# A change to a kernel

A Trainium2 kernel in raw Bass. Each change is traced through the code before it is run; then its result is given, and at the end why.

## The reference

~~~python
import numpy as np
import jax
import jax.numpy as jnp
def _softmax(x, axis=-1):
    return jax.nn.softmax(x, axis=axis)
def _gelu(x):
    return jax.nn.gelu(x, approximate=True)
def _silu(x):
    return jax.nn.silu(x)
def _sigmoid(x):
    return jax.nn.sigmoid(x)
def _layernorm(x, axis=-1, eps=1e-05):
    m = jnp.mean(x, axis=axis, keepdims=True)
    v = jnp.var(x, axis=axis, keepdims=True)
    return (x - m) / jnp.sqrt(v + eps)
def _scatter_add(tgt, idx, src, axis=0):
    return tgt.at[idx].add(src)
def _segment_sum(src, seg, n):
    return jax.ops.segment_sum(src, seg, n)
kernel_name = 'mk_gnn_resnorm_d1_gnn_r8_b59937'
def setup_inputs(seed: int=0):
    np.random.seed(seed)
    _w = jnp.asarray
    def _rec_inputs():
        import jax
        import jax.numpy as jnp
        _gk = jax.random.key(seed)
        x = 3.989e-05 + 0.1 * jax.random.normal(jax.random.fold_in(_gk, 1), (12500, 64), jnp.float32)
        _s = jax.random.randint(jax.random.fold_in(_gk, 2), (100000,), 0, 12500, jnp.int32)
        _d = jax.random.randint(jax.random.fold_in(_gk, 3), (100000,), 0, 12500, jnp.int32)
        _loop = jnp.arange(12500, dtype=jnp.int32)
        src = jnp.concatenate([_s, _d, _loop])
        dst = jnp.concatenate([_d, _s, _loop])
        _o = jnp.argsort(dst, stable=True)
        src = src[_o]
        dst = dst[_o]
        edge_type_64 = jax.random.randint(jax.random.fold_in(_gk, 12), (212500,), 0, 64, jnp.int32)
        return (x, src, dst, edge_type_64)
    x, src, dst, edge_type_64 = _rec_inputs()
    def _L0_gnn_setup():
        import jax, jax.numpy as jnp
        import numpy as np
        N_HOPS = 2
        NEG_SLOPE = 0.2
        def _hop(emb, head, tail, rel_e, W, N):
            a_input = jnp.concatenate([emb[head], emb[tail]], axis=-1)
            e = jnp.sum(a_input @ W * rel_e, axis=-1)
            e = jax.nn.leaky_relu(e, NEG_SLOPE)
            seg_max = jax.ops.segment_max(e, head, num_segments=N)
            ex = jnp.exp(e - seg_max[head])
            denom = jax.ops.segment_sum(ex, head, num_segments=N)
            alpha = ex / denom[head]
            agg = jax.ops.segment_sum(emb[tail] * alpha[:, None], head, num_segments=N)
            return agg + emb
        key = jax.random.key(seed)
        k1, k2, k3, k4, k5 = jax.random.split(key, 5)
        N, E, D, R = (12500, 200000, 64, 64)
        edge_index = jax.random.randint(k1, (2, E), 0, N, dtype=jnp.int64)
        edge_type = jax.random.randint(k2, (E,), 0, R, dtype=jnp.int64)
        entity_emb = jax.random.normal(k3, (N, D), dtype=jnp.float32) * 0.1
        relation_emb = jax.random.normal(k4, (R, D), dtype=jnp.float32) * 0.1
        W = jax.random.normal(k5, (2 * D, D), dtype=jnp.float32) * 0.1
        return {'edge_index': edge_index, 'edge_type': edge_type, 'entity_emb': entity_emb, 'relation_emb': relation_emb, 'W': W}
    _L0_gnn_all = _L0_gnn_setup()
    _L0_gnn_in = {k: v for k, v in _L0_gnn_all.items() if k in ('relation_emb', 'W')}
    del _L0_gnn_all
    return {'x': x, 'src': src, 'dst': dst, 'edge_type_64': edge_type_64, 'L0_gnn_relation_emb': _L0_gnn_in['relation_emb'], 'L0_gnn_W': _L0_gnn_in['W']}
def reference(x, src, dst, edge_type_64, L0_gnn_relation_emb, L0_gnn_W):
    import jax
    import jax.numpy as jnp
    def _L0_gnn_ref(edge_index, edge_type, entity_emb, relation_emb, W):
        import jax, jax.numpy as jnp
        import numpy as np
        N_HOPS = 2
        NEG_SLOPE = 0.2
        def _hop(emb, head, tail, rel_e, W, N):
            a_input = jnp.concatenate([emb[head], emb[tail]], axis=-1)
            e = jnp.sum(a_input @ W * rel_e, axis=-1)
            e = jax.nn.leaky_relu(e, NEG_SLOPE)
            seg_max = jax.ops.segment_max(e, head, num_segments=N)
            ex = jnp.exp(e - seg_max[head])
            denom = jax.ops.segment_sum(ex, head, num_segments=N)
            alpha = ex / denom[head]
            agg = jax.ops.segment_sum(emb[tail] * alpha[:, None], head, num_segments=N)
            return agg + emb
        head, tail = (edge_index[0], edge_index[1])
        N = entity_emb.shape[0]
        rel_e = relation_emb[edge_type]
        res = entity_emb
        emb = entity_emb
        for _ in range(N_HOPS):
            emb = _hop(emb, head, tail, rel_e, W, N)
            norm = jnp.maximum(jnp.linalg.norm(emb, axis=-1, keepdims=True), 1e-12)
            emb = emb / norm
            res = 0.5 * res + emb
        return res
    edge_index = jnp.stack([src, dst])
    x = _layernorm(x + _L0_gnn_ref(edge_index, edge_type_64, x, L0_gnn_relation_emb, L0_gnn_W), axis=-1)
    return x
_drawn_inputs = setup_inputs
def setup_inputs(seed=0):
    import zlib
    import numpy as np
    out = dict(_drawn_inputs(seed))
    spreads = {}
    factors = {'L0_gnn_relation_emb': 4.163, 'L0_gnn_W': 4.238}
    for name, (base, spread) in spreads.items():
        noise = np.random.default_rng([zlib.crc32(name.encode()), seed]).standard_normal(out[name].shape)
        drawn = base * np.exp(spread * noise) if base else spread * noise
        out[name] = jnp.asarray(drawn.astype(out[name].dtype))
    for name, factor in factors.items():
        out[name] = (out[name] * factor).astype(out[name].dtype)
    return out
~~~

## The kernel

This version passes the check below. Parts that the changes do not touch are left out, as marked.

~~~python
import concourse.bass as bass
from concourse import mybir
from contextlib import ExitStack
from itertools import count
def gnn_kernel(nc, x, src, dst, etype, rel, W, out):
    f32, i32, bf16, u16 = mybir.dt.float32, mybir.dt.int32, mybir.dt.bfloat16, mybir.dt.uint16
    ALU, ACT, AX = mybir.AluOpType, mybir.ActivationFunctionType, mybir.AxisListType
    L = 128
    N, D = x.shape
    E = src.shape[0]
    T = rel.shape[0]
    HOPS = 2
    NEG = -1.0e30
    V = D + 1
    NB = -(-(N + 1) // L)
    NP = NB * L
    WIDE = NP + L
    TOP = 14
    COLS = TOP * L
    RP, RC = 125, E // 125
    assert RP * RC == E and E + N <= L * COLS
    FC = COLS - RC
    assert L * FC <= N and N - L * FC <= RC
    KOFF = 128
    KMAX = N + 2 * KOFF
    CG = 32
    NGRP = -(-(E + N) // (L * CG))
    CHUNKS = NGRP * CG
    MW = 3 * L + 1
# ... lines 30 to 32 left out
    firsts = nc.dram_tensor("firsts", [COLS], f32, kind="Internal").ap()
    lasts = nc.dram_tensor("lasts", [COLS + 1], f32, kind="Internal").ap()
    links_d = nc.dram_tensor("links", [NGRP + 1, 2, CG], f32, kind="Internal").ap()
    first_ix = nc.dram_tensor("first_ix", [NGRP + 1, CG], i32, kind="Internal").ap()
    ctx = ExitStack()
    with ctx:
        def sem(name):
            return ctx.enter_context(nc.semaphore(name))
        def sb(scope, name, shape, dt=f32):
            return scope.enter_context(nc.sbuf_tensor(name, shape, dt))
        def pb(scope, name, shape, dt=f32):
            return scope.enter_context(nc.psum_tensor(name, shape, dt))
        def reached(step, k):
            return not isinstance(step, int) or step >= k
        class Count:
            def __init__(self, eng, s, start=0):
                self.eng, self.sem, self.n = eng, s, start
            def mark(self, ins):
                ins.then_inc(self.sem, 1)
                self.n += 1
                return self.n
            def need(self, value):
                self.eng.wait_ge(self.sem, value)
            def link(self, ins):
                self.need(self.mark(ins))
        ident = sb(ctx, "ident", [L, L])
        identb = sb(ctx, "identb", [L, L], bf16)
        ones = sb(ctx, "ones", [1, L])
        pcol = sb(ctx, "pcol", [L, 1])
        iota = sb(ctx, "iota", [L, L])
        tcol = sb(ctx, "tcol", [L, 1])
        wqp = sb(ctx, "wqp", [D, 2, T])
        v2 = sb(ctx, "v2", [2 * T, L], bf16)
        v2lo = sb(ctx, "v2lo", [2 * T, L], bf16)
        PT = sb(ctx, "PT", [2 * T, WIDE], bf16)
        PTlo = sb(ctx, "PTlo", [2 * T, WIDE], bf16)
        lessb = sb(ctx, "lessb", [L, L], bf16)
        ix = sb(ctx, "ix", [L, COLS], i32)
        offs = sb(ctx, "offs", [L, CHUNKS], bf16)
# ... lines 72 to 79 stand in the diff
            heads = sb(s0, "heads", [L, TOP, L])
            typi = sb(s0, "typi", [L, TOP * L], i32)
            typb = sb(s0, "typb", [L, TOP, L], bf16)
            headO = sb(s0, "headO", [L, COLS])
            chain = sb(s0, "chain", [NGRP + 1, 6, CG])
            chix = sb(s0, "chix", [NGRP + 1, CG], i32)
            none = sb(s0, "none", [1, 1])
            sgn = sb(s0, "sgn", [L, 16])
            shf = sb(s0, "shf", [L, 16])
            pbit = sb(s0, "pbit", [L, 4, 8], i32)
            pi = sb(s0, "pi", [L, 1], i32)
            raw = sb(s0, "raw", [L, 3, COLS], i32)
            hraw, traw, yraw = raw[:, 0, :], raw[:, 1, :], raw[:, 2, :]
            marks = sb(s0, "marks", [L, TOP, MW])
            xin = sb(s0, "xin", [L, NB, D])
            firstb = sb(s0, "firstb", [L, CHUNKS])
            eT = sb(s0, "eT", [D, 4 * L])
            w1 = sb(s0, "w1", [D, 3, D])
            wT = sb(s0, "wT", [D, 4, D])
            mid0 = sb(s0, "mid0", [T, 4 * L], bf16)
            onesq = sb(s0, "onesq", [L, L])
            psV = [pb(s0, f"psV{k}", [L, 8, L]) for k in range(2)]
            psK = [pb(s0, f"psK{k}", [L, 8, L], bf16) for k in range(2)]
            psE = pb(s0, "psE", [D, 4 * L])
            psP = pb(s0, "psP", [L, 4 * L])
            fill, const, edges, wloads, xloads, prep, zrow = (sem(n) for n in ("fill", "const", "edges", "wloads", "xloads", "prep", "zrow"))
            w_tr, w_ev, pt_tr, pt_ev, pt_mm, pt_out, pt_hi, pt_mid, prepb = (sem(n) for n in ("w_tr", "w_ev", "pt_tr", "pt_ev", "pt_mm", "pt_out", "pt_hi", "pt_mid", "prepb"))
            marked, ends_ok, typ_ok, ends_out, ends_in, chain_ok, first_in, metaw = (sem(n) for n in (
                "marked", "ends_ok", "typ_ok", "ends_out", "ends_in", "chain_ok", "first_in", "metaw"))
            k_rdy, v_rdy, k_tr, v_tr, k_ev, v_ev = (sem(n) for n in ("k_rdy", "v_rdy", "k_tr", "v_tr", "k_ev", "v_ev"))
            HALF = [(0, 8), (8, TOP)]
            PASSES = 2 * 11 + 1
            QB = -(-NB // 4)
            PASS_BUF, turns = [], 0
            for level in range(1, 19):
                turns += max(0, level - 14)
                if level >= 8:
                    PASS_BUF.append(turns % 2)
                    turns += min(level, 14) - 7
                    PASS_BUF.append(turns % 2)
                turns += min(level, 7)
            PASS_BUF.append(turns % 2)
            block = s0.enter_context(nc.Block())
            @block.sync
            def _(sp):
                sp.wait_ge(fill, 5)
                sp.dma_start(hraw[0:RP, 0:RC], src.rearrange("(p c) -> p c", c=RC)).then_inc(edges, 16)
                sp.dma_start(traw[0:RP, 0:RC], dst.rearrange("(p c) -> p c", c=RC)).then_inc(edges, 16)
                sp.dma_start(yraw[0:RP, 0:RC], etype.rearrange("(p c) -> p c", c=RC)).then_inc(edges, 16)
                sp.dma_start(w1[:, 0, :], W[D:2 * D, :]).then_inc(wloads, 16)
                sp.dma_start(w1[:, 1, :], W[0:D, :]).then_inc(wloads, 16)
                sp.dma_start(w1[0:T, 2, :], rel).then_inc(wloads, 16)
                sp.dma_start(xin[:, 0:NB - 1, :], x[0:(NB - 1) * L, :].rearrange("(b p) d -> p b d", p=L)).then_inc(xloads, 16)
                sp.dma_start(xin[0:N - (NB - 1) * L, NB - 1, :], x[(NB - 1) * L:N, :]).then_inc(xloads, 16)
# ... lines 134 to 148 left out
                sp.dma_start(marks_d.rearrange("(b p) w -> p b w", p=L), marks[:, :, :]).then_inc(metaw, 16)
# ... lines 150 to 154 left out
            def _(gp):
                nc.gpsimd.iota(hraw[:, 0:RC], pattern=[[1, RC]], base=L * FC - RP * RC, channel_multiplier=RC).then_inc(fill, 1)
                nc.gpsimd.iota(hraw[:, RC:COLS], pattern=[[1, FC]], base=0, channel_multiplier=FC).then_inc(fill, 1)
                nc.gpsimd.memset(traw[:, :], N).then_inc(fill, 1)
                nc.gpsimd.memset(yraw[:, :], 0).then_inc(fill, 1)
# ... lines 160 to 163 left out
                nc.gpsimd.affine_select(out=ident[:, :], in_=onesq[:, :], pattern=[[-1, L]], compare_op=ALU.is_equal,
                                        fill=0.0, base=0, channel_multiplier=1).then_inc(const, 1)
                nc.gpsimd.iota(pcol[:, :], pattern=[[0, 1]], base=0, channel_multiplier=1,
                               allow_small_or_imprecise_dtypes=True).then_inc(const, 1)
                nc.gpsimd.iota(iota[:, :], pattern=[[1, L]], base=0, channel_multiplier=0,
                               allow_small_or_imprecise_dtypes=True).then_inc(const, 1)
                nc.gpsimd.iota(pi[:, :], pattern=[[0, 1]], base=0, channel_multiplier=1).then_inc(const, 1)
            @block.tensor
            def _(pe):
                pe.wait_ge(const, 6)
                pe.wait_ge(wloads, 48)
                for k in range(3):
                    last = nc.tensor.transpose(psE[0:D, k * D:(k + 1) * D], w1[:, k, :], ident[0:D, 0:D])
                last.then_inc(w_tr, 1)
                pe.wait_ge(w_ev, 1)
                nc.tensor.matmul(psP[0:D, 0:T], wT[:, 1, :], wT[:, 2, :], start=True, stop=True).then_inc(w_tr, 1)
                pe.wait_ge(prepb, 1)
                def parts(n, w):
                    pe.wait_ge(pt_hi, n + 1)
                    nc.tensor.matmul(psP[:, 0:w], lessb[:, :], v2[:, 0:w] if n == 0 else PT[:, (n - 1) * 4 * L:(n - 1) * 4 * L + w],
                                     start=False, stop=True, skip_group_check=True).then_inc(pt_mm, 1)
                    pe.wait_ge(pt_mid, n + 1)
                    nc.tensor.matmul(psP[0:T, 0:w], lessb[0:T, 0:T], mid0[:, 0:w], start=False, stop=True, skip_group_check=True).then_inc(pt_mm, 1)
                pe.wait_ge(w_ev, 2)
                nc.tensor.matmul(psP[:, 0:D], wT[:, 2:4, :].rearrange("k a t -> k (a t)"), wT[:, 0, :], start=True, stop=True).then_inc(pt_mm, 1)
                parts(0, D)
                pe.wait_ge(xloads, 32)
                for q in range(QB):
                    n = min(4, NB - 4 * q)
                    if q:
                        pe.wait_ge(pt_ev, q)
                    for k in range(n):
                        last = nc.tensor.transpose(psE[0:D, k * L:(k + 1) * L], xin[:, 4 * q + k, :], ident[:, :])
                    last.then_inc(pt_tr, 1)
                    pe.wait_ge(pt_ev, q + 1)
                    pe.wait_ge(pt_out, q + 1)
                    nc.tensor.matmul(psP[:, 0:n * L], wqp[:, :, :].rearrange("d a t -> d (a t)"), eT[:, 0:n * L], start=True, stop=True).then_inc(pt_mm, 1)
                    parts(q + 1, n * L)
                pe.wait_ge(prep, 1)
                for n in range(PASSES):
                    for h, (b0, b1) in enumerate(HALF):
# ... lines 205 to 215 stand in the diff
                act.wait_ge(w_tr, 1)
                nc.scalar.copy(wT[:, 0:3, :].rearrange("p k c -> p (k c)"), psE[0:D, 0:3 * D])
                nc.scalar.copy(wT[:, 3, :], psE[0:D, 2 * D:3 * D]).then_inc(w_ev, 1)
                act.wait_ge(w_tr, 2)
                nc.scalar.copy(wqp[:, 0, :], psP[0:D, 0:T])
                nc.scalar.copy(wqp[:, 1, :], psP[0:D, 0:T]).then_inc(w_ev, 1)
                def parts(n, hi, lo, w):
                    act.wait_ge(pt_mm, 3 * n + 1)
                    nc.scalar.copy(hi, psP[:, 0:w]).then_inc(pt_hi, 1)
                    act.wait_ge(pt_mm, 3 * n + 2)
                    nc.scalar.copy(mid0[:, 0:w], psP[0:T, 0:w])
                    nc.scalar.copy(hi[T:2 * T], psP[T:2 * T, 0:w]).then_inc(pt_mid, 1)
                    act.wait_ge(pt_mm, 3 * n + 3)
                    nc.scalar.copy(lo, psP[0:T, 0:w]).then_inc(pt_out, 1)
                act.wait_ge(prepb, 1)
                parts(0, v2[:, 0:D], v2lo[0:T, 0:D], D)
                for q in range(QB):
                    n = min(4, NB - 4 * q)
                    act.wait_ge(pt_tr, q + 1)
                    nc.scalar.copy(eT[:, 0:n * L], psE[:, 0:n * L]).then_inc(pt_ev, 1)
                    parts(q + 1, PT[:, 4 * q * L:(4 * q + n) * L], PTlo[0:T, 4 * q * L:(4 * q + n) * L], n * L)
                for n in range(PASSES):
# ... lines 238 to 246 stand in the diff
                state = {"buf": 0, "pass": 0}
                kdone, vdone = [0, 0], [0, 0]
                dve.wait_ge(const, 6)
                nc.vector.tensor_copy(identb[:, :], ident[:, :])
                nc.vector.memset(PT[:, NP:WIDE], 0.0)
                nc.vector.memset(PTlo[0:T, NP:WIDE], 0.0)
                nc.vector.memset(PTlo[T:2 * T, :], 0.0)
                nc.vector.memset(v2[:, D:L], 0.0)
                nc.vector.memset(v2lo[:, :], 0.0)
                nc.vector.tensor_scalar(tcol[:, :], pcol[:, :], float(T), float(-T), ALU.is_ge, ALU.mult)
                at.link(nc.vector.tensor_scalar(lessb[:, :], ident[:, :], -1.0, None, ALU.mult))
                dve.sem_inc(prepb, 1)
                at.link(nc.vector.tensor_tensor(tcol[:, :], tcol[:, :], pcol[:, :], ALU.add))
                for j in range(8):
                    last = nc.vector.tensor_scalar(pbit[:, 0, j:j + 1], pi[:, :], j, None, ALU.logical_shift_right)
                at.link(last)
                at.link(nc.vector.tensor_scalar(pbit[:, 1, :], pbit[:, 0, :], 1, None, ALU.bitwise_and))
                at.link(nc.vector.tensor_copy(sgn[:, 8:16], pbit[:, 1, :]))
                nc.vector.tensor_tensor(sgn[:, 1:7], sgn[:, 8:14], sgn[:, 9:15], ALU.not_equal)
                nc.vector.tensor_copy(sgn[:, 0:1], sgn[:, 8:9])
                at.link(nc.vector.tensor_copy(sgn[:, 7:8], sgn[:, 14:15]))
                at.link(nc.vector.tensor_copy(shf[:, 0:8], sgn[:, 0:8]))
                nc.vector.tensor_scalar(sgn[:, 8:9], shf[:, 0:1], -1.0, 1.0, ALU.mult, ALU.add)
                at.link(nc.vector.tensor_scalar(sgn[:, 9:10], shf[:, 7:8], -1.0, 1.0, ALU.mult, ALU.add))
                at.link(nc.vector.tensor_scalar(shf[:, 0:10], sgn[:, 0:10], float(KMAX), None, ALU.mult))
# ... lines 272 to 289 stand in the diff
                    at.need(max(vdone[h] for h in halves))
                    for lo, hi, m, t in spots:
                        last = nc.vector.tensor_copy(t, lo(pay))
                    kept = at.mark(last)
                    for lo, hi, m, t in spots:
                        nc.vector.tensor_tensor(lo(b), lo(a), hi(a), ALU.min)
                    for r in rest:
                        nc.vector.tensor_copy(r(b), r(a))
                    at.need(kept)
                    for lo, hi, m, t in spots:
                        last = nc.vector.copy_predicated(lo(pay), m, hi(pay))
                    moved = at.mark(last)
                    for lo, hi, m, t in spots:
                        last = nc.vector.tensor_tensor(hi(b), lo(a), hi(a), ALU.max)
                    k = at.mark(last)
                    at.need(moved)
                    for lo, hi, m, t in spots:
                        last = nc.vector.copy_predicated(hi(pay), m, t)
                    v = at.mark(last)
                    for h in halves:
                        kdone[h], vdone[h] = k, v
# ... lines 311 to 331 stand in the diff
                    for view, s, o in views:
                        part = view(a).bitcast(u16)
                        last = nc.vector.tensor_scalar(part, part, s, o, ALU.mult, ALU.add)
                    k = at.mark(last)
                    for h in halves:
                        kdone[h] = k
# ... lines 338 to 357 stand in the diff
                    dve.sem_inc(v_rdy, 1)
                def take(h):
                    dve.wait_ge(k_ev, 2 * state["pass"] + h + 1)
                    dve.wait_ge(v_ev, 2 * state["pass"] + h + 1)
                def whole(pairs, rest=()):
                    compare(pairs, rest, (0, 1))
                    state["buf"] = 1 - state["buf"]
                def halves(make, first, after):
                    start = state["buf"]
                    for h, (b0, b1) in enumerate(HALF):
                        state["buf"] = start
                        if first:
                            take(h)
                        compare(make(b0, b1), (), (h,))
                        state["buf"] = 1 - start
                        if after:
                            after(h)
                    if first:
                        state["pass"] += 1
                def low_steps(n, flipped, after):
                    for bit in range(n - 1, -1, -1):
                        make = lambda b0, b1: [low_bit(bit, b0, b1)]
                        first, last = flipped and bit == n - 1, after is not None and bit == 0
                        if first or last:
                            halves(make, first, after if last else None)
                        else:
                            whole(make(0, TOP))
                for level in range(1, 19):
                    if level < 8:
                        turn(turned(level), (0, 1))
                    elif level >= 15:
                        turn(turned(level), (0, 1))
                        for bit in range(level - 15, 0, -1):
                            whole(*top_bit(bit))
                        halves(lambda b0, b1: top_bit(0, b0, b1)[0], False, hand)
                    if level >= 8:
                        low_steps(min(level, 14) - 7, True, hand)
                    def onward(h):
                        if 8 <= level + 1 <= 14:
                            turn(turned(level + 1, *HALF[h]), (h,))
                        hand(h)
# ... lines 399 to 413 stand in the diff
                nc.vector.tensor_scalar(marks[:, :, 2 * L + 1:3 * L], marks[:, :, 2 * L + 1:3 * L], NEG, None, ALU.mult).then_inc(marked, 1)
                nc.vector.memset(none[:, :], -1.0)
                for h in range(2):
                    take(h)
                nc.vector.tensor_scalar(headO[:, :], kO[:, :, :].rearrange("p b c -> p (b c)").bitcast(u16), float(-KOFF), None, ALU.add).then_inc(ends_ok, 1)
                at.link(nc.vector.tensor_copy(ix[:, :], payO[:, :, :].rearrange("p b c -> p (b c)")))
                at.link(nc.vector.tensor_scalar(ix[:, :], ix[:, :], T.bit_length() - 1, None, ALU.logical_shift_right))
                dve.wait_ge(ends_in, 48)
                nc.vector.tensor_copy(chix[:, :], chain[:, 0, :])
                nc.vector.tensor_tensor(chain[:, 3, :], chain[:, 0, :], chain[:, 1, :], ALU.is_equal)
                at.link(nc.vector.tensor_tensor(chain[:, 5, :], chain[:, 0, :], chain[:, 2, :], ALU.is_equal))
                at.link(nc.vector.tensor_tensor(chain[:, 4, :], chain[:, 3, :], chain[:, 5, :], ALU.mult))
                nc.vector.tensor_scalar(chain[:, 4:6, :], chain[:, 4:6, :], -1.0, -NEG, ALU.add, ALU.mult).then_inc(chain_ok, 1)
                dve.wait_ge(first_in, 16)
                at.link(nc.vector.tensor_tensor(offs[:, :], headO[:, 0:CHUNKS], firstb[:, :], ALU.subtract))
                dve_at["n"] = at.n
        bank = lambda scope, name, parts=L: pb(scope, name, [parts, 4 * L])
        gath = [[sem(f"gath{p}{j}") for j in range(4)] for p in range(2)]
        fpl, fdl, mtl, lkl = ([sem(f"{n}{p}") for p in range(2)] for n in ("fpl", "fdl", "mtl", "lkl"))
        tbl = [sem(f"tbl{p}") for p in range(2)]
        ix_ok, lr_ok, cst, acc0, oht_ok, x_ok, lg_ok, lt_ok, az_ok, row_ok, d_ok, col_ok, ae_ok, ar_ok, w_ok, ws_ok, sc_ok, y_ok, acc_ok = (sem(n) for n in (
            "ix_ok", "lr_ok", "cst", "acc0", "oht_ok", "x_ok", "lg_ok", "lt_ok", "az_ok", "row_ok", "d_ok", "col_ok", "ae_ok", "ar_ok", "w_ok", "ws_ok",
            "sc_ok", "y_ok", "acc_ok"))
        e_in = [sem(f"e_in{k}") for k in range(NB // 7)]
        n_tr, nrow, nsq, nsum, nroot, rooted, e_new, T_new, eT_new, m_new, m2_new, m3_new, hi_new, mid_new, p_new, tabw, n_out, y_out = (sem(n) for n in (
            "n_tr", "nrow", "nsq", "nsum", "nroot", "rooted", "e_new", "T_new", "eT_new", "m_new", "m2_new", "m3_new", "hi_new", "mid_new", "p_new", "tabw", "n_out", "y_out"))
        hop_n = sem("hop_n")
        sp_turns = sem("sp_turns")
        pe_turns, dve_turns, pool_turns = sem("pe_turns"), sem("dve_turns"), sem("pool_turns")
        hop_at = {"n": 0}
        G = sb(ctx, "G", [L, 2, CG, L + D])
        ixs = sb(ctx, "ixs", [L, 2, CG], i32)
        acc = sb(ctx, "acc", [V, WIDE])
        USES = [-(-NGRP // 2), NGRP // 2]
        PAIRS = (NGRP - 1) // 2
        assert NGRP % 2
        NG = 7
        NS = NB // NG
# ... lines 452 to 459 left out
        for hop in range(HOPS):
# ... lines 461 to 463 left out
            with ExitStack() as s2:
                wr = sb(s2, f"wr{hop}", [L, 2, CG // 2, V])
                oht = sb(s2, f"oht{hop}", [2 * T, 4, 8, L], bf16)
                tb = sb(s2, f"tb{hop}", [2 * T, 2, CG // 2 * L], bf16)
# ... lines 468 to 511 left out
                def _(sp):
                    sp.dma_start(tb[:, 0, :], types_lin[0:HL].partition_broadcast(2 * T)).then_inc(tbl[0], 16)
                    sp.dma_start(fp[0:1, 0, :], first_ix[0:1, :]).then_inc(fpl[0], 16)
                    def step(g, p, k, logits, sums):
# ... lines 516 to 520 left out
                        sp.dma_start(tb[:, 1, :], types_lin[bass.ds(g * 2 * HL + HL, HL)].partition_broadcast(2 * T)).then_inc(tbl[1], 16)
                        sp.wait_ge(oht_ok, O0 + 4 * g + 2)
                        sp.sem_inc(sp_turns, 1)
                        sp.dma_start(tb[:, 0, :], types_lin[bass.ds(g * 2 * HL + 2 * HL, HL)].partition_broadcast(2 * T)).then_inc(tbl[0], 16)
# ... lines 525 to 557 left out
                def _(pe):
# ... lines 559 to 573 left out
                    def step(g, p, k, logits, sums):
                        pq, q = 1 - p, g - 1
                        for u in range(CG):
# ... lines 577 to 590 left out
                            if u == 0:
# ... lines 592 to 594 left out
                                nc.tensor.transpose(psL[0:CG, 0:L], logit[:, pq, :], ident[:, :]).then_inc(lt_ok, 1)
                            if u == 4:
                                pe.wait_ge(az_ok, G0 + q + 1)
                                pe.sem_inc(pe_turns, 1)
                                nc.tensor.matmul(psL[0:1, L:L + CG], mx[:, 0:1], ident[0:CG, 0:CG], start=True, stop=True)
                                nc.tensor.matmul(psL[0:1, L + CG:L + 2 * CG], mx[:, L - 1:L], ident[0:CG, 0:CG], start=True, stop=True).then_inc(row_ok, 1)
# ... lines 601 to 604 left out
                            if u == 9:
# ... lines 606 to 608 left out
                                nc.tensor.transpose(psL[:, 256:256 + CG], arg[:, :], ident[0:CG, 0:CG]).then_inc(w_ok, 1)
# ... lines 610 to 616 left out
                def _(act):
                    nc.scalar.copy(psI[:, 0:L], iota[:, :]).then_inc(cst, 1)
                    def step(g, p, k, logits, sums):
# ... lines 620 to 630 left out
                        nc.scalar.copy(aS[:, pq, :], psL[0:V, 224:224 + CG]).then_inc(ws_ok, 1)
                        act.wait_ge(ws_ok, G0 + q + 1)
                        for v in range(CG):
                            h = v // 16
                            if v % 16 == 0:
                                if reached(g, 2):
                                    act.wait_ge(y_ok, C0 + CG * (q - 1) + 16 * (h + 1))
                                nc.scalar.copy(wr[:, h, :, D], wS[:, pq, 16 * h:16 * h + 16])
# ... lines 639 to 641 left out
                def _(dve):
# ... lines 643 to 647 left out
                    def step(g, p, k, logits, sums):
                        pq, q = 1 - p, g - 1
                        kq = k if p else k - 1
                        if sums:
                            dve.wait_ge(lg_ok, C0 + CG * g)
                            nc.vector.scalar_tensor_tensor(logit[:, pq, :], logit[:, pq, :], 0.2, logit[:, pq, :], ALU.mult, ALU.max).then_inc(lr_ok, 1)
                        if logits and (not hop or reached(g, 1)):
                            nc.vector.tensor_copy(ixs[:, 1 - p, :], ix[:, bass.ds(CG * g + CG, CG)]).then_inc(ix_ok, 1)
                        for u in range(CG):
                            if logits:
# ... lines 658 to 671 left out
                                nc.vector.tensor_tensor_reduce(junk[:, u % 8, :], psX[:, u % 8, 0:L + D], G[:, p, u, :], 1.0, 0.0,
                                                               ALU.mult, ALU.add, logit[:, p, u:u + 1]).then_inc(lg_ok, 1)
                            if not sums:
                                continue
                            if u == 1:
                                dve.wait_ge(lt_ok, G0 + q + 1)
                                dve.wait_ge(mtl[pq], 16 * (hop * USES[pq] + kq + 1))
                                link(nc.vector.tensor_tensor(lT[:, :], psL[0:CG, 0:L], mt[:, pq, 0:L], ALU.add))
                            if u == 2:
                                link(nc.vector.tensor_tensor_scan(fw[:, :], mt[:, pq, 2 * L:3 * L], lT[:, :], NEG, ALU.add, ALU.max))
                            if u == 3:
                                nc.vector.tensor_tensor_scan(mx[:, ::-1], mt[:, pq, 2 * L + 1:MW][:, ::-1], fw[:, ::-1], NEG, ALU.add, ALU.max).then_inc(az_ok, 1)
                            if u == 5:
# ... lines 685 to 687 left out
                                link(nc.vector.tensor_tensor_scan(srow[:, 1:CG + 1], lk[:, pq, 0, :], psL[0:1, L + CG:L + 2 * CG], srow[:, 0:1], ALU.add, ALU.max))
                            if u == 6:
                                link(nc.vector.tensor_tensor(car[:, :], srow[:, 0:CG], lk[:, pq, 1, :], ALU.add))
                                link(nc.vector.tensor_tensor(ref[:, :], psL[0:1, L:L + CG], car[:, :], ALU.max))
                                nc.vector.tensor_tensor(dec[:, :], car[:, :], ref[:, :], ALU.subtract).then_inc(d_ok, 1)
                            if u == 8:
                                dve.wait_ge(col_ok, G0 + q + 1)
                                link(nc.vector.scalar_tensor_tensor(arg[:, :], mt[:, pq, L:2 * L], psL[0:CG, 192:193], mx[:, :], ALU.add, ALU.max))
                                nc.vector.tensor_tensor(arg[:, :], lT[:, :], arg[:, :], ALU.subtract).then_inc(ar_ok, 1)
                            for v in ((2 * (u - 14), 2 * (u - 14) + 1) if 14 <= u < 30 else ()):
# ... lines 698 to 710 left out
                                nc.vector.scalar_tensor_tensor(spot, spot, aS[:, pq, v:v + 1], psY[:, v % 8, :], ALU.mult, ALU.add).then_inc(acc_ok, 1)
# ... lines 712 to 714 left out
                    nc.vector.memset(srow[:, :], NEG)
# ... lines 716 to 721 left out
            with ExitStack() as s3:
# ... lines 723 to 730 left out
                psQ = pb(s3, f"psQn{hop}", [2 * T, 2, 8 * L])
                midn = sb(s3, f"midn{hop}", [T, 2, NG * L], bf16)
# ... lines 733 to 738 left out
                spots = G[:, :, :, :].rearrange("l p u w -> l (p u) w")
                def rows_of(b0, b1):
                    assert b0 // (NB // 2) == (b1 - 1) // (NB // 2)
                    side = b0 // (NB // 2)
                    return spots[:, b0 - side * NB // 2:b1 - side * NB // 2, side * D:(side + 1) * D]
                def lot(g):
                    return rows_of(g * NG, (g + 1) * NG)
                def table_work():
                    order = [("turn", 0)]
                    for t in range(NS + 1):
                        if t < NS:
                            order.append(("product", t))
                        if t + 1 < NS:
                            order.append(("turn", t + 1))
                        if t:
                            order.append(("second", t - 1))
                        if t < NS:
                            order.append(("first", t))
                    at = 0
                    for g in range(NS):
                        n = 0 if g < 3 else (1 if g % 3 == 0 else 2)
                        yield g, order[at:at + n]
                        at += n
                    yield NS, order[at:]
                @block.sync
                def _(sp):
# ... lines 765 to 779 left out
                    else:
                        sp.dma_start(out[(NB - 1) * L:N, :], res[0:N - (NB - 1) * L, NB - 1, :]).then_inc(y_out, 16)
# ... lines 782 to 792 left out
                def _(pe):
                    def rows(g):
                        if g >= 2:
                            pe.wait_ge(nrow, hop * NS + g - 1)
                        for k in range(NG):
                            b = g * NG + k
                            last = nc.tensor.transpose(psR[:, g % 2, k * V:(k + 1) * V], acc[:, b * L:(b + 1) * L], ident[0:V, 0:V])
                        last.then_inc(n_tr, 1)
                    halves = (slice(0, 4 * L), slice(4 * L, NG * L))
                    def turn(g):
# ... lines 803 to 805 left out
                        for k in range(NG):
                            last = nc.tensor.transpose(psE[:, k, :], rows_of(g * NG + k, g * NG + k + 1)[:, 0, :], ident[:, :])
                        last.then_inc(T_new, 1)
                    def product(g):
# ... lines 810 to 814 left out
                        for w in halves:
                            last = nc.tensor.matmul(psQ[:, g % 2, w], both, flat[:, w], start=True, stop=True)
                        last.then_inc(m_new, 1)
                    def first_off(g):
                        pe.wait_ge(hi_new, g + 1)
                        for w in halves:
                            last = nc.tensor.matmul(psQ[:, g % 2, w], lessb[:, :], PT[:, cols(g)][:, w], start=False, stop=True, skip_group_check=True)
                        last.then_inc(m2_new, 1)
                    def second_off(g):
                        pe.wait_ge(mid_new, g + 1)
                        for w in halves:
                            last = nc.tensor.matmul(psQ[0:T, g % 2, w], lessb[0:T, 0:T], midn[:, g % 2, w], start=False, stop=True, skip_group_check=True)
                        last.then_inc(m3_new, 1)
# ... lines 828 to 837 left out
                def _(act):
# ... lines 839 to 844 left out
                    def turned_out(g):
# ... lines 846 to 848 left out
                        nc.scalar.copy(eTn[:, g % 2, :, :], psE[:, 0:NG, :]).then_inc(eT_new, 1)
                    def high(g):
                        act.wait_ge(m_new, g + 1)
                        nc.scalar.copy(PT[:, cols(g)], psQ[:, g % 2, 0:NG * L]).then_inc(hi_new, 1)
                    def middle(g):
# ... lines 854 to 856 left out
                        nc.scalar.copy(midn[:, g % 2, :], psQ[0:T, g % 2, 0:NG * L])
                        nc.scalar.copy(PT[T:2 * T, cols(g)], psQ[T:2 * T, g % 2, 0:NG * L]).then_inc(mid_new, 1)
                    def low(g):
                        act.wait_ge(m3_new, g + 1)
                        nc.scalar.copy(PTlo[0:T, cols(g)], psQ[0:T, g % 2, 0:NG * L]).then_inc(p_new, 1)
# ... lines 862 to 879 left out
                def _(dve):
# ... lines 881 to 885 left out
                    def gather(g):
# ... lines 887 to 890 left out
                        link(nc.vector.tensor_tensor(agg[:, g % 2, :, :], sums[:, :, 0:D], over(0, g), ALU.mult))
                        nc.vector.sem_inc(nrow, 1)
                        dve.wait_ge(e_in[g], 48 if final else 16)
                        if final:
                            link(nc.vector.scalar_tensor_tensor(res[:, part(g), :], res[:, part(g), :], 2.5, lot(g), ALU.mult, ALU.add))
                        nc.vector.tensor_tensor(lot(g), lot(g), agg[:, g % 2, :, :], ALU.add).then_inc(nsq, 1)
                    def sum_up(g, n, scale, low, op):
                        dve.wait_ge(nsum, n + 1)
                        link(nc.vector.tensor_reduce(st[:, 3, part(g)], tmp[:, n % 2, :, :], AX.X, ALU.add))
                        nc.vector.tensor_scalar(st[:, 5 if op == ALU.add else 1, part(g)], st[:, 3, part(g)], scale, low, ALU.mult, op).then_inc(nroot, 1)
                    def unit(g, n):
                        dve.wait_ge(rooted, n + 1)
                        link(nc.vector.reciprocal(st[:, 0, part(g)], st[:, 2, part(g)]))
                        nc.vector.tensor_tensor(lot(g), lot(g), over(0, g), ALU.mult).then_inc(e_new, 1)
                        if final:
                            dve.wait_ge(e_new, hop * NS + g + 1)
                            link(nc.vector.scalar_tensor_tensor(res[:, part(g), :], res[:, part(g), :], 0.5, lot(g), ALU.mult, ALU.add))
                    def center(g):
                        link(nc.vector.tensor_reduce(st[:, 4, part(g)], res[:, part(g), :], AX.X, ALU.add))
                        link(nc.vector.tensor_scalar(st[:, 4, part(g)], st[:, 4, part(g)], 1.0 / D, None, ALU.mult))
                        nc.vector.tensor_tensor(res[:, part(g), :], res[:, part(g), :], over(4, g), ALU.subtract).then_inc(nsq, 1)
                    def normal(g, n):
                        dve.wait_ge(rooted, n + 1)
                        link(nc.vector.reciprocal(st[:, 7, part(g)], st[:, 6, part(g)]))
                        nc.vector.tensor_tensor(res[:, part(g), :], res[:, part(g), :], over(7, g), ALU.mult).then_inc(n_out, 1)
                    if final:
                        for g in range(NS + 1):
# ... lines 918 to 920 left out
                            if g:
                                sum_up(g - 1, n - 1, 1.0 / D, 1e-5, ALU.add)
# ... lines 923 to 941 left out
def kernel(**inputs):
# ... lines 943 to 948 left out
    for name in _INS:
        a = _np.ascontiguousarray(inputs[name])
        arrays[f"in_{name}_dram"] = a
        args.append(nc.dram_tensor(f"in_{name}_dram", a.shape, _mybir.dt.from_np(a.dtype), kind="ExternalInput").ap())
# ... lines 953 to 957 left out
~~~

## The check

Each version is built for the chip and then run in the instruction-level simulator with its race detector on. The run must end, and the outputs must be finite and agree with the reference within bounds. A version can fail by a data race, a semaphore race, a deadlock, NaN or inf, wrong values, a read of memory that it has not written, or a refusal by the build. The simulator fills memory that was never written with NaN and refuses most reads of bytes that still belong to an earlier tile.

## Change 1, to the kernel above

~~~diff
--- before.py
+++ after.py
@@ -72,8 +72,9 @@
         dve_n = sem("dve_n")
         dve_at = {"n": 0}
         with ExitStack() as s0:
-            keys = [sb(s0, f"keys{k}", [L, TOP, L], bf16) for k in range(2)]
-            pay = sb(s0, "pay", [L, TOP, L])
+            keys = [sb(s0, f"keys{k}", [L, L, TOP], bf16) for k in range(2)]
+            pay = sb(s0, "pay", [L, L, TOP])
+            kO = sb(s0, "keyO", [L, TOP, L], bf16)
             swap = sb(s0, "swap", [L, 2, TOP * L // 2], u16)
             held = sb(s0, "held", [L, TOP * L // 2])
             payO = sb(s0, "payO", [L, TOP, L])
@@ -205,11 +206,11 @@
                         src_k = keys[PASS_BUF[n]]
                         pe.wait_ge(k_rdy, 2 * n + h + 1)
                         for b in range(b0, b1):
-                            last = nc.tensor.transpose(psK[h][:, b - b0, :], src_k[:, b, :], identb[:, :])
+                            last = nc.tensor.transpose(psK[h][:, b - b0, :], src_k[:, :, b], identb[:, :])
                         last.then_inc(k_tr, 1)
                         pe.wait_ge(v_rdy, 2 * n + h + 1)
                         for b in range(b0, b1):
-                            last = nc.tensor.transpose(psV[h][:, b - b0, :], pay[:, b, :], ident[:, :])
+                            last = nc.tensor.transpose(psV[h][:, b - b0, :], pay[:, :, b], ident[:, :])
                         last.then_inc(v_tr, 1)
             @block.scalar
             def _(act):
@@ -238,9 +239,9 @@
                     end = n == PASSES - 1
                     for h, (b0, b1) in enumerate(HALF):
                         act.wait_ge(k_tr, 2 * n + h + 1)
-                        nc.scalar.copy(keys[PASS_BUF[n] ^ end][:, b0:b1, :], psK[h][:, 0:b1 - b0, :]).then_inc(k_ev, 1)
+                        nc.scalar.copy(kO[:, b0:b1, :] if end else keys[PASS_BUF[n]][:, :, b0:b1].rearrange("p c b -> p b c"), psK[h][:, 0:b1 - b0, :]).then_inc(k_ev, 1)
                         act.wait_ge(v_tr, 2 * n + h + 1)
-                        nc.scalar.copy((payO if end else pay)[:, b0:b1, :], psV[h][:, 0:b1 - b0, :]).then_inc(v_ev, 1)
+                        nc.scalar.copy(payO[:, b0:b1, :] if end else pay[:, :, b0:b1].rearrange("p c b -> p b c"), psV[h][:, 0:b1 - b0, :]).then_inc(v_ev, 1)
             @block.vector
             def _(dve):
                 at = Count(dve, dve_n, dve_at["n"])
@@ -272,18 +273,16 @@
                 at.link(nc.vector.tensor_scalar(sgn[:, 0:10], sgn[:, 0:10], -2.0, 1.0, ALU.mult, ALU.add))
                 dve.wait_ge(fill, 5)
                 dve.wait_ge(edges, 48)
-                k0 = keys[0][:, :, :].rearrange("p b c -> p (b c)").bitcast(u16)
+                k0 = keys[0][:, :, :].rearrange("p c b -> p (c b)").bitcast(u16)
                 nc.vector.tensor_scalar(k0, hraw[:, :], float(N), float(KOFF), ALU.min, ALU.add)
-                at.link(nc.vector.scalar_tensor_tensor(pay[:, :, :].rearrange("p b c -> p (b c)"), traw[:, :], float(T), yraw[:, :], ALU.mult, ALU.add))
+                at.link(nc.vector.scalar_tensor_tensor(pay[:, :, :].rearrange("p c b -> p (c b)"), traw[:, :], float(T), yraw[:, :], ALU.mult, ALU.add))
                 kdone[0] = kdone[1] = vdone[0] = vdone[1] = at.n
                 dve.sem_inc(prep, 1)
                 def compare(pairs, rest, halves):
                     a, b = keys[state["buf"]], keys[1 - state["buf"]]
                     spots = []
-                    for lo, hi, n, o, y in pairs:
-                        m = swap[:, state["buf"], o:o + n].rearrange("p (x y) -> p x y", y=y)
-                        t = held[:, o:o + n].rearrange("p (x y) -> p x y", y=y)
-                        spots.append((lo, hi, m, t))
+                    for lo, hi, n, o, fold in pairs:
+                        spots.append((lo, hi, fold(swap[:, state["buf"], o:o + n]), fold(held[:, o:o + n])))
                     at.need(max(kdone[h] for h in halves))
                     for lo, hi, m, t in spots:
                         nc.vector.tensor_tensor(m, lo(a), hi(a), ALU.is_gt)
@@ -311,21 +310,30 @@
                 def low_bit(bit, b0, b1):
                     y = 1 << bit
                     def side(k):
-                        return lambda a: a[:, b0:b1, :].rearrange("p b (x two y) -> p (b x) two y", two=2, y=y)[:, :, k, :]
-                    return (side(0), side(1), (b1 - b0) * L // 2, b0 * L // 2, y)
+                        def view(a):
+                            v = a[:, :, b0:b1].rearrange("p (x two y) b -> p x two y b", two=2, y=y)[:, :, k, :, :]
+                            return v.rearrange("p x y b -> p x (y b)") if b1 - b0 == TOP else v
+                        return view
+                    def fold(v):
+                        if b1 - b0 == TOP:
+                            return v.rearrange("p (x r) -> p x r", r=y * TOP)
+                        return v.rearrange("p (x y b) -> p x y b", y=y, b=b1 - b0)
+                    return (side(0), side(1), (b1 - b0) * L // 2, b0 * L // 2, fold)
                 def top_bit(bit, b0=0, b1=TOP):
+                    def fold(n):
+                        return lambda v: v.rearrange("p (c b) -> p c b", b=n)
                     if bit == 0:
                         def side(k):
-                            return lambda a: a[:, b0:b1, :].rearrange("p (g two) c -> p g two c", two=2)[:, :, k, :]
-                        return [(side(0), side(1), (b1 - b0) * L // 2, b0 * L // 2, L)], []
+                            return lambda a: a[:, :, b0:b1].rearrange("p c (g two) -> p c g two", two=2)[:, :, :, k]
+                        return [(side(0), side(1), (b1 - b0) * L // 2, b0 * L // 2, fold((b1 - b0) // 2))], []
                     if bit == 1:
                         def side(k):
-                            return lambda a: a[:, 0:12, :].rearrange("p (g two h) c -> p g two (h c)", two=2, h=2)[:, :, k, :]
-                        return [(side(0), side(1), 6 * L, 0, 2 * L)], [lambda a: a[:, 12:14, :]]
+                            return lambda a: a[:, :, 0:12].rearrange("p c (g two h) -> p c g two h", two=2, h=2)[:, :, :, k, :]
+                        return [(side(0), side(1), 6 * L, 0, lambda v: v.rearrange("p (c g h) -> p c g h", g=3, h=2))], [lambda a: a[:, :, 12:14]]
                     if bit == 2:
-                        return [(lambda a: a[:, 0:4, :], lambda a: a[:, 4:8, :], 4 * L, 0, L),
-                                (lambda a: a[:, 8:10, :], lambda a: a[:, 12:14, :], 2 * L, 4 * L, L)], [lambda a: a[:, 10:12, :]]
-                    return [(lambda a: a[:, 0:6, :], lambda a: a[:, 8:14, :], 6 * L, 0, L)], [lambda a: a[:, 6:8, :]]
+                        return [(lambda a: a[:, :, 0:4], lambda a: a[:, :, 4:8], 4 * L, 0, fold(4)),
+                                (lambda a: a[:, :, 8:10], lambda a: a[:, :, 12:14], 2 * L, 4 * L, fold(2))], [lambda a: a[:, :, 10:12]]
+                    return [(lambda a: a[:, :, 0:6], lambda a: a[:, :, 8:14], 6 * L, 0, fold(6))], [lambda a: a[:, :, 6:8]]
                 def turn(views, halves):
                     at.need(max(kdone[h] for h in halves))
                     a = keys[state["buf"]]
@@ -338,20 +346,20 @@
                 def turned(level, b0=0, b1=TOP):
                     c, o = -1.0, float(KMAX)
                     if level == 1:
-                        return [(lambda a: a[:, :, :].rearrange("p b (x two y) -> p (b x) two y", two=2, y=2)[:, :, 1, :], c, o)]
+                        return [(lambda a: a[:, :, :].rearrange("p (x two y) b -> p x two (y b)", two=2, y=2)[:, :, 1, :], c, o)]
                     if level <= 6:
                         y = 1 << (level - 1)
-                        return [(lambda a: a[:, :, :].rearrange("p b (x four y) -> p (b x) four y", four=4, y=y)[:, :, 1:3, :], c, o)]
+                        return [(lambda a: a[:, :, :].rearrange("p (x four y) b -> p x four (y b)", four=4, y=y)[:, :, 1:3, :].rearrange("p x h r -> p x (h r)"), c, o)]
                     if level == 7:
-                        return [(lambda a, k=k: a[:, :, k * 64:(k + 1) * 64], sgn[:, j:j + 1], shf[:, j:j + 1]) for k, j in ((0, 0), (1, 8))]
+                        return [(lambda a, k=k: a[:, k * 64:(k + 1) * 64, :], sgn[:, j:j + 1], shf[:, j:j + 1]) for k, j in ((0, 0), (1, 8))]
                     if level <= 13:
                         j = level - 7
-                        return [(lambda a: a[:, b0:b1, :], sgn[:, j:j + 1], shf[:, j:j + 1])]
+                        return [(lambda a: a[:, :, b0:b1], sgn[:, j:j + 1], shf[:, j:j + 1])]
                     if level == 14:
-                        return [(lambda a, k=k: a[:, b0:b1, :].rearrange("p (g two) c -> p g two c", two=2)[:, :, k, :], sgn[:, j:j + 1], shf[:, j:j + 1])
+                        return [(lambda a, k=k: a[:, :, b0:b1].rearrange("p c (g two) -> p c g two", two=2)[:, :, :, k], sgn[:, j:j + 1], shf[:, j:j + 1])
                                 for k, j in ((0, 7), (1, 9))]
                     where = {15: [(1, 3), (5, 7), (9, 11), (13, 14)], 16: [(0, 2), (6, 10)], 17: [(4, 12)], 18: [(0, 8)]}[level]
-                    return [(lambda a, r=r: a[:, r[0]:r[1], :], c, o) for r in where]
+                    return [(lambda a, r=r: a[:, :, r[0]:r[1]], c, o) for r in where]
                 def hand(h):
                     at.need(max(kdone[h], vdone[h]))
                     dve.sem_inc(k_rdy, 1)
@@ -399,15 +407,15 @@
                     to_pass = 8 <= level + 1 <= 14 or level == 18
                     low_steps(min(level, 7), level >= 8, onward if to_pass else None)
                 last_buf = state["buf"]
-                kT, kO = keys[last_buf], keys[1 - last_buf]
-                at.link(nc.vector.tensor_scalar(heads[:, :, :].rearrange("p b c -> p (b c)"),
-                                                kT[:, :, :].rearrange("p b c -> p (b c)").bitcast(u16), float(-KOFF), None, ALU.add))
-                at.link(nc.vector.tensor_copy(typi[:, :], pay[:, :, :].rearrange("p b c -> p (b c)")))
+                kT = keys[last_buf][:, :, :].rearrange("p c b -> p b c")
+                payT = pay[:, :, :].rearrange("p c b -> p b c")
+                at.link(nc.vector.tensor_scalar(heads[:, :, :], kT.bitcast(u16), float(-KOFF), None, ALU.add))
+                at.link(nc.vector.tensor_copy(typi[:, :].rearrange("p (b c) -> p b c", c=L), payT))
                 at.link(nc.vector.tensor_scalar(typi[:, :], typi[:, :], T - 1, None, ALU.bitwise_and))
                 nc.vector.tensor_copy(typb[:, :, :].rearrange("p b c -> p (b c)"), typi[:, :]).then_inc(typ_ok, 1)
                 nc.vector.memset(marks[:, :, 2 * L:2 * L + 1], NEG)
                 nc.vector.memset(marks[:, :, 3 * L:MW], NEG)
-                nc.vector.tensor_scalar(marks[:, :, 0:L], pay[:, :, :], float(N * T) - 0.5, NEG, ALU.is_ge, ALU.mult)
+                nc.vector.tensor_scalar(marks[:, :, 0:L], payT, float(N * T) - 0.5, NEG, ALU.is_ge, ALU.mult)
                 nc.vector.tensor_tensor(marks[:, :, L:2 * L], heads[:, :, :], heads[:, :, 0:1].to_broadcast([L, TOP, L]), ALU.not_equal)
                 at.link(nc.vector.tensor_tensor(marks[:, :, 2 * L + 1:3 * L], heads[:, :, 1:L], heads[:, :, 0:L - 1], ALU.not_equal))
                 nc.vector.tensor_scalar(marks[:, :, L:2 * L], marks[:, :, L:2 * L], NEG, None, ALU.mult)
~~~

### Trace

1. The diff, hunk by hunk.
 - Hunk 1: `keys` and `pay` become `[L, L, TOP]`, partition, column c, block b. A new `kO` `[L, TOP, L]` bf16 is added.
 - Hunk 2: PE transposes read `src_k[:, :, b]` and `pay[:, :, b]`.
 - Hunk 3: ACT writes back through a permuted view. The last pass writes `kO` and `payO`.
 - Hunk 4: the initial fill uses a flat `(c b)` view, and `compare` takes a `fold` function for `swap` and `held`.
 - Hunk 5: the `low_bit` and `top_bit` views are rewritten.
 - Hunk 6: the `turned` views are rewritten.
 - Hunk 7: the consumers `heads`, `typi` and `marks` read the permuted `kT` and `payT`.

2. Space. `kO` costs 14*128*2 = 3584 B per partition. The ctx tensors up to `offs` add to 64456 B, of which `PT` and `PTlo` are 25344 each, `ix` 7168 and `offs` 3520. In s0: `keys`, `pay`, `payO`, `heads`, `typi` and `headO` take 43008. `kO`, `swap`, `held` and `typb` take 14336. `raw` is 21504, `marks` 21560, `xin` 25088 and `firstb` 7040. The rest is about 6570. The total is near 203600 B. The Trainium skill's SBUF page gives about 208 KiB usable, 212992 B, so roughly 9 KB remains. No PSUM tensor grows.

3. Initial fill. `k0` is `keys[0]` flat, 1792 elements, and `hraw` is 1792 wide. Element j used to land at b=j//128, c=j%128 and now lands at c=j//14, b=j%14. Does this damage the sort? `pay` uses the same flat order, so each key stays with its payload. The network is data-oblivious and accepts any starting order. Only the order among equal keys can change, and that changes just the order of edges within one node. The sums are then equal up to rounding.

4. PE reads. `src_k[:, :, b]` is [128 partitions, 128 elements at step 14], 28 bytes for bf16, aligned to the element. `pay[:, :, b]` has step 56 bytes. Partitions come from dim 0, as the engine needs. The output `psK[h][:, b - b0, :]` stays dense with an even run and a 4-byte start, so the paired 2-byte transpose writes remain in place.

5. ACT write-back. `keys[PASS_BUF[n]][:, :, b0:b1].rearrange("p c b -> p b c")` is [128, 8, 128] for h=0 and [128, 6, 128] for h=1, steps 1 and 14. The source `psK[h][:, 0:b1 - b0, :]` has the same shape and order. Element (b, c) goes to c*14+b, which is where the next PE or DVE read looks.

6. Final pass, n=22, `end` true. Who writes `kO` before it is read? ACT writes 0:8 and 8:14, each with a `k_ev` increment. DVE calls `take(h)` for both h before `headO` reads `kO[...]` flat in (b c) order. The local assignment of `kO` in the vector body is gone, so the name resolves to the outer tensor. `payO` keeps its old layout, so `ix` is right. `heads` reads `keys[last_buf]`, which ACT no longer touches in that pass.

7. `low_bit`, whole, bit 6: y=64, x=1, view [p, 1, 896]; `fold` gives r=64*14=896. Bit 0: y=1, x=64, r=14, count 896 = `TOP*L/2`. Merging (y b) is legal because b is complete: step 14, count 14, inner step 1. Halves, h=0: view [p, x, y, 8], steps 28y, 14, 1; `fold` of 512 elements has the same shape. For h=1, 384 elements start at offset 512, ending at 896. Is the pattern too deep for `tensor_tensor`? It has three free dims, and the Trainium skill's DVE operand page names the layout as three 3-D patterns; partitions are counted separately. `copy_predicated` has the same depth; its limit is not stated there, which leaves a small residual doubt.

8. `top_bit`. Bit 3: 0:6 against 8:14, rest 6:8, 6*128=768 elements. Bit 2: 0:4 against 4:8 and 8:10 against 12:14, rest 10:12, offsets 0 and 512, lengths 512 and 256. Bit 1: g=3, two, h=2 over 12 blocks gives [128, 3, 2], 768 elements; rest 12:14. Bit 0: g=4 or 3 with `fold((b1 - b0) // 2)`, 512 or 384 elements. All blocks of the target key buffer are written.

9. `turned`. Level 1 selects c bit 1, as before. Level 2: y=2, x=16, quarters 1:3, merge (h r) with h step 28 and r count 28, which is contiguous. Level 6: y=32, x=1, h step 448, r 448. Level 7 takes c 0:64 and 64:128. Level 14 takes even and odd b inside a half, step 2. Levels 15 to 18 select the same block ranges. The u16 view is the same width as bf16, so strides survive the cast.

10. Races from interleaving. While DVE works on b 8:14, PE and ACT may touch b 0:8 of the same rows. Do bytes meet? For bf16, row c holds bytes 28c to 28c+15 for half 0 and 28c+16 to 28c+27 for half 1. For `pay` the split is at 56c+32. They are disjoint. Would overlapping bounding spans count? The old level 14 turn ran two interleaved in-place views back to back with no wait and passed, so spans alone were not enough to fail there. The waits in `compare`, `kept`, `moved`, `kdone` and `vdone`, still cover each true overlap, and `swap` and `held` keep the same contiguous offsets per half.

11. Consumers. `heads[:, :, :]` takes `kT.bitcast(u16)` in order p b c. `typi` is seen as p b c with c=128, matching `payT`. `marks[:, :, 0:L]` is [p, 14, 128], matching `payT`. `hand` has waited for `kdone` and `vdone` before these reads, and the last ACT pass writes neither source.

12. Weighing. No count, shape or wait disagrees. The riskiest new access is the half-interleaved write of `keys` and `pay` by ACT beside DVE work. It is closed by the byte split in step 10 and by the `k_ev`/`v_ev` waits in `take`. The remaining doubt is the builder's view of three free dims in `copy_predicated` and of the strided same-width bitcast. The forecast is a pass.

Verdict before the run: it passes the check (chance of passing: 83 in 100).

### Result

The version passed the check. It also gave the right result on a Trainium2 chip.

## Why change 1 passed

A near version gave wrong values:

~~~text
output 0 (12500, 64): relative error 3.782e-01 (under 2e-2 is asked for); farthest at (7787, 53): 1.842203140258789 for -1.0166195631027222
~~~

From that version to this one:

~~~diff
--- before.py
+++ after.py
@@ -347,5 +347,5 @@
                     c, o = -1.0, float(KMAX)
                     if level == 1:
-                        return [(lambda a: a[:, :, :].rearrange("p (x two) b -> p x two b", two=2)[:, :, 1, :], c, o)]
+                        return [(lambda a: a[:, :, :].rearrange("p (x two y) b -> p x two (y b)", two=2, y=2)[:, :, 1, :], c, o)]
                     if level <= 6:
                         y = 1 << (level - 1)
~~~

The relaid views in `turned` are one place where a small slip breaks this version, because they must pick the same positions as before in the `[L, L, TOP]` layout. Level 1 compares neighbouring columns with `low_bit(0, ...)`, so the direction of a pair must depend on column bit 1. `"p (x two y) b -> p x two (y b)", two=2, y=2` with index 1 picks columns 2, 3, 6, 7 and so on, and both columns of a pair are mirrored alike.

Level 2 then mirrors quarters `1:3` with `y=2`, which is bit 1 xor bit 2. The bit 1 terms cancel and leave bit 2. The later levels cancel in the same way.

The near version has `"p (x two) b -> p x two b"`, which picks columns 1, 3, 5 and so on. A plain key is then compared with `KMAX` minus its neighbour, where `KMAX` is 12756. After level 2 the turns applied to a column add up to bit 0 xor bit 1 xor bit 2, and no later level removes the extra part. Keys stay finite but are misordered, and some remain mirrored when they are read as heads. That fits relative error 3.782e-01, with no race or NaN reported. The two versions differ in that line alone. The rule comes from the code.

The trace in hindsight. The forecast was right. Step 9 decided it: "Level 1 selects c bit 1, as before" is the fact on which the near version fails. It was stated without a trip of the cancellation with level 2, and step 12 placed the main risk elsewhere.

Step 6 has one false remark: `keys[last_buf]`, "which ACT no longer touches in that pass". The old line wrote `keys[PASS_BUF[n] ^ end]`, the buffer then read as `kO = keys[1 - last_buf]`, so the final pass did not write `keys[last_buf]` before either.

The recounts hold: 64456 B, `r=64*14=896`, halves of 512 and 384 elements, and the byte splits at 28c+16 and 56c+32. The build and both runs settle the doubts about `copy_predicated` with three free dims and the strided `bitcast(u16)`.

To carry over. When a bitonic sort's layout is permuted, check for each level which index bit the mirroring view selects and that it cancels with the next level's. A view on the neighbouring bit can fit in shape and still leave keys mirrored.
